# A change to a kernel

A Trainium2 kernel in raw Bass. Each change is traced through the code before it is run; then its result is given, and at the end why.

## The inputs

The reference program's inputs, by name, type and shape:

~~~text
x: float32 [4, 256, 256]
ctx_512: float32 [4, 256, 64]
L0_attn_Wq: float32 [256, 256]
L0_attn_Wk: float32 [256, 256]
L0_attn_Wv: float32 [256, 256]
L0_attn_Wo: float32 [256, 256]
L0_attn_rms_w: float32 [256]
L0_xattn_W_k: float32 [64, 64]
L0_xattn_b_k: float32 [64]
L0_xattn_ln_gamma: float32 [256]
L0_xattn_ln_beta: float32 [256]
L0_ffn_Wr: float32 [256, 8]
L0_ffn_We: float32 [8, 256, 256]
L0_ffn_be: float32 [8, 256]
~~~

## The kernel

This version passes the check below. Parts that the changes do not touch are left out, as marked.

~~~python
from contextlib import ExitStack
import numpy as np
import concourse.bass as bass
from concourse import mybir
F32 = mybir.dt.float32
F32R = mybir.dt.float32r
U32 = mybir.dt.uint32
ALU = mybir.AluOpType
ACT = mybir.ActivationFunctionType
AX_X = mybir.AxisListType.X
P = 128
B, T, D = 4, 256, 256
TILES = T // P
KC = D // P
# ... lines 15 to 20 stand in the diff
UNITS = TILES * E // 2
LN_EPS, RMS_EPS, SIM_EPS = 1e-5, 1e-5, 1e-6
SIM_SCALE = T ** -0.5
FRONT_STEPS, BACK_STEPS = 2, 14
C_IDENT = 0
C_COS = C_IDENT + P
C_SIN = C_COS + TILES * ROT
# ... lines 28 to 34 stand in the diff
    f = np.float32
    start = 2.0 ** (-2.0 ** (-(np.log2(H) - 3)))
    slopes = np.array([start * start ** i for i in range(H)], f)
    r = np.exp(-slopes.astype(np.float64))
    pos = np.arange(P)
    c = np.zeros((P, C_ALL), f)
    c[:, C_IDENT:C_IDENT + P] = np.eye(P, dtype=f)
    freq = (f(1.0 / 1024.0) ** np.linspace(0.0, 1.0, ROT, dtype=f)).astype(f)
    theta = (np.arange(T, dtype=f)[:, None] * freq[None, :]).astype(f).astype(np.float64)
    cos = np.cos(theta).reshape(TILES, P, ROT).transpose(1, 0, 2)
    sin = np.sin(theta).reshape(TILES, P, ROT).transpose(1, 0, 2)
    c[:, C_COS:C_SIN] = cos.reshape(P, -1)
    c[:, C_SIN:C_KDEC] = np.stack([sin, -sin], axis=2).reshape(P, -1)
    c[:, C_KDEC:C_QDEC] = r[None, :] ** (P - 1.0 - pos[:, None])
# ... lines 49 to 65 stand in the diff
    def begin(self, i):
        self.i, self.n = i, 0
    def tick(self):
        self.n += 1
        return 1
    def now(self):
        return self.i * self.each + self.n
def decoder_layer(nc, x, ctx, wq, wk, wv, wo, rms_w, w_k, b_k, ln_gamma, ln_beta, wr, we, be,
                  consts, decay, out):
    with ExitStack() as stack:
        def sb(name, shape, dt=F32):
            return stack.enter_context(nc.sbuf_tensor(name, shape, dt))
# ... lines 78 to 84 stand in the diff
        rms_col = sb("rms_col", [P, KC])
        w_ctx = sb("w_ctx", [DC, DC])
        w_ctxT = sb("w_ctxT", [DC, DC])
        b_ctx = sb("b_ctx", [DC, 1])
        gam = sb("gam", [P, T])
        bet = sb("bet", [P, T])
        w_r = sb("w_r", [P, KC, E])
        w_r_s = [sb(f"w_r_{n}", [P, KC, E], F32R) for n in ("hi", "lo")]
        w_e = sb("w_e", [P, KC, E * D])
        w_e_s = [sb(f"w_e_{n}", [P, KC, E * D], F32R) for n in ("hi", "lo")]
        b_e = sb("b_e", [E, D])
        nhalf = sb("nhalf", [P, 2])
        onescol = sb("onescol", [P, 1])
        ident = cst[:, C_IDENT:C_IDENT + P]
        xin = sb("xin", [P, TILES, D])
        xres = sb("xres", [P, TILES, D])
        cin = sb("cin", [P, TILES, DC])
        ctxT = sb("ctxT", [DC, T])
        kvT = sb("kvT", [DC, T])
        kv = sb("kv", [P, TILES, DC])
        stats = [sb(f"stats{n}", [P, TILES, 6]) for n in range(4)]
        mv = [sb(f"mv{n}", [P, TILES, 2]) for n in range(4)]
        ve = [sb(f"ve{n}", [P, TILES]) for n in range(4)]
        rs = [sb(f"rs{n}", [P, TILES]) for n in range(4)]
        norm = [sb(f"norm{n}", [P, TILES, D]) for n in range(3)]
        h1T = [sb(f"h1T_{n}", [P, KC, T], F32R) for n in ("hi", "lo")]
        qk = sb("qk", [P, TILES, 2 * D])
# ... lines 112 to 123 stand in the diff
        rms_rs = sb("rms_rs", [P, TILES])
        x1 = sb("x1", [P, TILES, D])
        pT = sb("pT", [P, KC, T])
        pkvT = sb("pkvT", [DC, T])
        sim_b = sb("sim_b", [P, TILES])
        z = sb("z", [P, TILES, T])
        zg = sb("zg", [P, TILES, T])
        zb = sb("zb", [P, TILES, T])
        zmax = sb("zmax", [P, TILES])
        nmax = sb("nmax", [P, TILES])
        ez = sb("ez", [P, TILES, T])
        esum = sb("esum", [P, TILES])
        rsum = sb("rsum", [P, TILES])
        x2 = sb("x2", [P, TILES, D])
        h3T = [sb(f"h3T_{n}", [P, KC, T], F32R) for n in ("hi", "lo")]
        lg = sb("lg", [P, TILES, E])
# ... lines 140 to 142 left out
        onehot = sb("onehot", [P, TOP, TILES, E])
# ... lines 144 to 147 left out
        gpart = sb("gpart", [P, TOP, TILES, E])
        gate = sb("gate", [P, TILES, E])
        gateT = sb("gateT", [E, T])
        acc = sb("acc", [P, TILES, D])
        outb = sb("outb", [P, TILES, D])
        bank = [stack.enter_context(nc.psum_tensor(f"bank{n}", [P, 512], F32)) for n in range(6)]
        ebank = [stack.enter_context(nc.psum_tensor(f"ebank{n}", [P, 512], F32)) for n in range(2)]
        s_x, s_ctx = sem("x_loaded"), sem("ctx_loaded")
        s_cst, s_dec, s_wqkv, s_wo, s_wx, s_gb, s_wr, s_be = (
            sem(f"{n}_loaded") for n in ("consts", "decay", "wqkv", "wo", "wctx", "gamma_beta", "wr", "be"))
        s_we = [sem(f"we{k}_loaded") for k in range(KC)]
        s_const = sem("pool_consts_ready")
        s_hi, s_lo = sem("weights_high_parts"), sem("weights_low_parts")
        s_wqkv_hi, s_wqkv_lo = sem("wqkv_high_parts"), sem("wqkv_low_parts")
        v_front, v_back = sem("vector_front_step"), sem("vector_back_step")
        s_wo_scaled = sem("wo_scaled")
        s_wctxT_ps, s_wctxT = sem("wctxT_in_psum"), sem("wctxT_ready")
        s_var = [sem(f"ln{n}_variance") for n in (1, 2, 3)]
        s_rstd = [sem(f"ln{n}_rstd") for n in (1, 2, 3)]
        s_norm = [sem(f"ln{n}_normalized") for n in (1, 2, 3)]
        s_nT_ps = [sem(f"ln{n}_transposed") for n in (1, 2, 3)]
        s_nT = [sem(f"ln{n}_T_on_sbuf") for n in (1, 2, 3)]
        s_nT_lo = [sem(f"ln{n}_T_low_part") for n in (1, 2, 3)]
# ... lines 171 to 177 stand in the diff
        s_ss, s_y = sem("square_sums"), sem("attention_projected")
        s_rms_var, s_rms_rstd, s_x1 = sem("rms_variance"), sem("rms_rstd"), sem("x1_ready")
        s_c_ps, s_c = sem("context_step_in_psum"), sem("context_step_on_sbuf")
        s_pk_ps, s_pk = sem("pkv_in_psum"), sem("pkv_on_sbuf")
        s_sim = sem("similarity_in_psum")
        s_sv, s_sr, s_sb = sem("sim_variance"), sem("sim_rstd"), sem("sim_shift")
        s_z, s_nm, s_ez, s_x2 = (sem("sim_normalized"), sem("sim_negmax"), sem("sim_exp"), sem("x2_ready"))
        s_lg, s_gd, s_ge, s_gate = sem("logits"), sem("gate_difference"), sem("gate_exp"), sem("gates_ready")
        s_gT_ps, s_gT, s_gb_ps, s_acc = (sem("gatesT_in_psum"), sem("gatesT_on_sbuf"),
                                         sem("expert_bias_in_psum"), sem("accumulator_ready"))
        s_ex, s_exd = sem("expert_pair_in_psum"), sem("expert_products_added")
        s_st0, s_st1 = sem("tile0_stored"), sem("tile1_stored")
# ... lines 190 to 196 left out
            body(B + 1, False, False, True)
        @block.sync
        def _(sp):
            def load_x(i):
                sp.dma_start(xin[:], x[i].rearrange("(t p) d -> p t d", p=P)).then_inc(s_x, 16)
# ... lines 202 to 208 stand in the diff
            def body(i, front, back, rest):
                if front and back:
                    sp.wait_ge(s_norm[0], TILES * i)
                    sp.wait_ge(s_xres, i)
# ... lines 213 to 220 stand in the diff
            sp.wait_ge(s_st0, 16 * B)
            sp.wait_ge(s_st1, 16 * B)
        @block.gpsimd
        def _(pool):
            nc.gpsimd.memset(nhalf[:], -0.5).then_inc(s_const, 1)
# ... lines 226 to 228 left out
            def rsqrt(dst, src, i, ready, done, each=1):
                pool.wait_ge(ready, each * (i + 1))
                nc.gpsimd.tensor_tensor(dst[:], src[:], nhalf[:], ALU.pow).then_inc(done, 1)
            def body(i, front, back, rest):
                if front:
                    rsqrt(rs[0], ve[0], i, s_var[0], s_rstd[0])
                if back:
                    rsqrt(rs[3], ve[3], i - 1, s_sv, s_sr)
                for t in range(TILES if front else 0):
                    pool.wait_ge(s_qk, TILES * i + t + 1)
                    v = qk[:, t, :].rearrange("p (h a r) -> p h a r", a=2, r=DH // 2)
                    for a in range(2):
                        at = C_SIN + (t * 2 + a) * ROT
# ... lines 242 to 255 stand in the diff
                        nc.gpsimd.tensor_tensor(w_e_s[1][:, c], w_e[:, c], w_e_s[0][:, c].bitcast(F32),
                                                ALU.subtract).then_inc(s_lo, 1)
                if front:
                    rsqrt(rms_rs, rms_ve, i, s_rms_var, s_rms_rstd, TILES)
                    rsqrt(rs[1], ve[1], i, s_var[1], s_rstd[1])
            passes(pool, body)
        @block.scalar
        def _(act):
            act.dma_start(cst[:], consts).then_inc(s_cst, 16)
            act.dma_start(cin[:], ctx[0].rearrange("(t p) d -> p t d", p=P)).then_inc(s_ctx, 16)
# ... lines 266 to 268 left out
            for c in range(KC):
# ... lines 270 to 275 left out
            act.copy(w_qkv_s[0][:], w_qkv[:]).then_inc(s_wqkv_hi, 1)
            act.wait_ge(s_wctxT_ps, 1)
            act.copy(w_ctxT[:], bank[5][0:DC, 0:DC]).then_inc(s_wctxT, 1)
            act.wait_ge(s_cst, 16)
            act.wait_ge(s_wx, 32)
            act.wait_ge(s_const, 3)
            def body(i, front, back, rest):
                j = i - 1
                def transposed(n, b, banks, dst):
                    for t in range(TILES):
# ... lines 286 to 306 stand in the diff
                    vp = vpad[:, t].rearrange("p (k a) n -> p k (a n)", a=2)
                    for a in range(2):
# ... lines 309 to 314 stand in the diff
                        act.activation(z[:, t], bank[4][:, t * T:(t + 1) * T], ACT.Identity, bias=sim_b[:, t:t + 1],
                                       scale=rs[3][:, t:t + 1]).then_inc(s_z, 1)
                if front:
# ... lines 318 to 337 stand in the diff
                    for c in range(KC):
# ... lines 339 to 345 stand in the diff
                    act.copy(gateT[:], ebank[1][0:E, 0:T]).then_inc(s_gT, 1)
                for t in range(TILES if front else 0):
                    act.wait_ge(s_at_ps, TILES * i + t + 1)
                    src = bank[t][:, 0:D].rearrange("p (g n) -> p g n", g=GROUPS)
                    act.activation(sqT[:, t], src, ACT.Square)
                    act.copy(attT[:, t], src).then_inc(s_at, 1)
            passes(act, body)
        @block.vector
        def _(dve):
            vf, vb = Count(FRONT_STEPS), Count(BACK_STEPS)
            def ln_stats(n, src, ready):
                for t in range(TILES):
                    nc.vector.bn_stats(stats[n][:, t, :], src(t))
                dve.drain()
                for t in range(TILES):
                    nc.vector.bn_aggr(mv[n][:, t, :], stats[n][:, t, :])
                dve.drain()
                nc.vector.tensor_scalar(ve[n][:], mv[n][:, :, 1], SIM_EPS if n == 3 else LN_EPS, None,
                                        ALU.add).then_inc(ready, 1)
            def ln_apply(n, src, b):
                dve.wait_ge(s_rstd[n], b + 1)
                for t in range(TILES):
                    nc.vector.tensor_scalar(norm[n][:, t, :], src[:, t, :], mv[n][:, t, 0:1], rs[n][:, t:t + 1],
                                            ALU.subtract, ALU.mult).then_inc(s_norm[n], 1)
            def low_parts(n, b, banks, dst):
                for t in range(TILES):
                    dve.wait_ge(s_nT[n], TILES * b + t + 1)
                    cols = slice(t * P, (t + 1) * P)
                    nc.vector.tensor_tensor(dst[1][:, :, cols], banks[t][:, 0:D].rearrange("p (c n) -> p c n", c=KC),
                                            dst[0][:, :, cols].bitcast(F32), ALU.subtract).then_inc(s_nT_lo[n], 1)
            def add_experts(b, u):
                t, q = divmod(u, E // 2)
                dve.wait_ge(s_ex, UNITS * b + u + 1)
                for k in range(2):
                    e = 2 * q + k
                    last = e == E - 1
                    if last and not (isinstance(b, int) and b == 0):
                        dve.wait_ge(s_st0 if t == 0 else s_st1, 16 * b)
                    nc.vector.scalar_tensor_tensor(
                        out=outb[:, t, :] if last else acc[:, t, :], in0=ebank[q % 2][:, k * D:(k + 1) * D],
                        scalar=gate[:, t, e:e + 1], in1=acc[:, t, :], op0=ALU.mult,
                        op1=ALU.add).then_inc(s_exd, 1)
                    if not last:
                        dve.wait_ge(s_exd, E * TILES * b + 2 * u + k + 1)
            def body(i, front, back, rest):
# ... lines 391 to 393 left out
                def rotate(t):
                    dve.wait_ge(s_qk, TILES * i + t + 1)
                    rows = qk[:, t, :].rearrange("p (h r) -> p h r", r=DH // 2)[:, :, 0:ROT]
                    cos = cst[:, C_COS + t * ROT:C_COS + (t + 1) * ROT].unsqueeze(1).to_broadcast([P, 4 * H, ROT])
                    ra = rot_a[:, t].rearrange("p h a r -> p (h a) r")
                    rb = rot_b[:, t].rearrange("p h a r -> p (h a) r")
                    nc.vector.tensor_tensor(ra, rows, cos, ALU.mult).then_inc(v_front, vf.tick())
                    dve.wait_ge(v_front, vf.now())
                    dve.wait_ge(s_rb, 2 * (TILES * i + t + 1))
                    nc.vector.tensor_tensor(rows, ra, rb, ALU.add).then_inc(s_rot, 1)
                def softmax_input(t):
                    dve.wait_ge(s_z, TILES * j + t + 1)
                    nc.vector.tensor_tensor(zg[:, t], z[:, t], gam[:], ALU.mult)
                    dve.drain()
                    nc.vector.tensor_tensor_reduce(out=zb[:, t], in0=zg[:, t], in1=bet[:], scale=1.0,
                                                   scalar=-3.0e38, op0=ALU.add, op1=ALU.max,
                                                   accum_out=zmax[:, t:t + 1]).then_inc(v_back, vb.tick())
                    dve.wait_ge(v_back, vb.now())
                    nc.vector.tensor_scalar(nmax[:, t:t + 1], zmax[:, t:t + 1], -1.0, None,
                                            ALU.mult).then_inc(s_nm, 1)
                def residual2(t):
                    dve.wait_ge(s_ez, TILES * j + t + 1)
                    nc.vector.reciprocal(rsum[:, t:t + 1], esum[:, t:t + 1]).then_inc(v_back, vb.tick())
                    dve.wait_ge(v_back, vb.now())
# ... lines 418 to 427 stand in the diff
                    dve.drain()
                    for t in range(TILES):
                        nc.vector.max(top[:, t, :], lg[:, t, :]).then_inc(v_back, vb.tick())
                    dve.wait_ge(v_back, vb.now())
                    nc.vector.tensor_tensor(gdiff[:], top[:, :, 1], top[:, :, 0], ALU.subtract).then_inc(s_gd, 1)
# ... lines 433 to 437 left out
                    iota = cst[:, C_IOTA:C_IOTA + E].unsqueeze(1).to_broadcast([P, TILES, E])
                    for k in range(TOP):
                        nc.vector.tensor_tensor(onehot[:, k], iota, idxf[:, :, k:k + 1].to_broadcast([P, TILES, E]),
# ... lines 441 to 446 left out
                    nc.vector.tensor_tensor(gw[:, 1, :], gexp[:], gw[:, 0, :], ALU.mult).then_inc(v_back, vb.tick())
                    dve.wait_ge(v_back, vb.now())
                    for k in range(TOP):
                        nc.vector.tensor_tensor(gpart[:, k], onehot[:, k],
                                                gw[:, k, :].unsqueeze(2).to_broadcast([P, TILES, E]),
                                                ALU.mult).then_inc(v_back, vb.tick())
                    dve.wait_ge(v_back, vb.now())
                    nc.vector.tensor_tensor(gate[:], gpart[:, 0], gpart[:, 1], ALU.add).then_inc(s_gate, 1)
                def late(u):
                    if rest:
                        add_experts(i - 2, u)
# ... lines 458 to 467 stand in the diff
                    nc.vector.tensor_tensor(w_qkv_s[1][:], w_qkv[:], w_qkv_s[0][:].bitcast(F32),
# ... lines 469 to 479 stand in the diff
                                                   op0=ALU.mult, op1=ALU.mult).then_inc(s_sb, 1)
                if front and not back:
                    dve.wait_ge(s_wo, 16 * (1 + KC))
                    for c in range(KC):
# ... lines 484 to 490 stand in the diff
                if front:
                    rotate(0)
# ... lines 493 to 533 stand in the diff
                        nc.vector.tensor_scalar(rms_ve[:, t:t + 1], bank[4 + t][:, 0:1], 1.0 / D, RMS_EPS,
                                                ALU.mult, ALU.add).then_inc(s_rms_var, 1)
                    dve.wait_ge(s_rms_rstd, i + 1)
                    dve.wait_ge(s_xres, i + 1)
                    for t in range(TILES):
                        dve.wait_ge(s_y, TILES * i + t + 1)
                        nc.vector.scalar_tensor_tensor(out=x1[:, t, :], in0=bank[2 + t][:, 0:D],
                                                       scalar=rms_rs[:, t:t + 1], in1=xres[:, t, :],
# ... lines 542 to 550 stand in the diff
                assert (not front or vf.n == vf.each) and (not back or vb.n == vb.each), (vf.n, vb.n)
            passes(dve, body)
        @block.tensor
        def _(pe):
            pe.wait_ge(s_cst, 16)
            pe.wait_ge(s_wx, 32)
            pe.transpose(bank[5][0:DC, 0:DC], w_ctx[:], ident[0:DC, 0:DC]).then_inc(s_wctxT_ps, 1)
            pe.wait_ge(s_wctxT, 1)
            def split_product(dst, a, b, a_cols, b_cols):
                parts = [(0, 0), (1, 0), (0, 1)]
                for n, (ka, kb) in enumerate(parts):
                    for c in range(KC):
                        mm = pe.matmul(dst, a[ka][:, c, a_cols], b[kb][:, c, b_cols],
                                       start=(n == 0 and c == 0), stop=(n == 2 and c == KC - 1))
                return mm
            def transposes(n, b, banks):
                for t in range(TILES):
                    pe.wait_ge(s_norm[n], TILES * b + t + 1)
                    for c in range(KC):
                        mm = pe.transpose(banks[t][:, c * P:(c + 1) * P], norm[n][:, t, c * P:(c + 1) * P], ident)
                    mm.then_inc(s_nT_ps[n], 1)
            def body(i, front, back, rest):
                j = i - 1
                first = isinstance(i, int) and i == 0
                def expert_unit(there, b, u):
                    if not there:
                        return
                    t, q = divmod(u, E // 2)
                    if u == 0:
                        pe.wait_ge(s_acc, b + 1)
                    elif u >= 2:
                        pe.wait_ge(s_exd, 2 * (UNITS * b + u - 1))
                    split_product(ebank[q % 2][:], h3T, w_e_s, slice(t * P, (t + 1) * P),
                                  slice(2 * q * D, 2 * (q + 1) * D)).then_inc(s_ex, 1)
                def qkv(t):
                    pe.wait_ge(s_nT_lo[0], TILES * i + t + 1)
                    cols = slice(t * P, (t + 1) * P)
                    split_product(bank[t][:], h1T, w_qkv_s, cols, slice(0, 2 * D))
                    pe.wait_ge(s_c, 3 * i + 1 + t)
                    split_product(bank[2 + t][:, 0:D], h1T, w_qkv_s, cols, slice(2 * D, 3 * D)).then_inc(s_qkv_ps, 1)
# ... lines 591 to 603 stand in the diff
                    else:
                        pe.wait_ge(s_qd, i + 1)
# ... lines 606 to 616 stand in the diff
                                mm = pe.matmul(bank[t][32 * q:32 * q + 32, g * P:(g + 1) * P],
                                               state[:, g, 32 * q:32 * q + 32], qd[:, g, :], start=False, stop=True)
                    mm.then_inc(s_at_ps, 1)
                def project(t):
                    pe.wait_ge(s_at, TILES * i + t + 1)
                    for g in range(GROUPS):
                        mm = pe.matmul(bank[4 + t][:, 0:1], sqT[:, t, g, :], onescol[:],
                                       start=(g == 0), stop=(g == GROUPS - 1))
                    mm.then_inc(s_ss, 1)
                    for g in range(GROUPS):
                        mm = pe.matmul(bank[2 + t][:, 0:D], attT[:, t, g, :], w_o[:, g, :],
                                       start=(g == 0), stop=(g == GROUPS - 1))
                    mm.then_inc(s_y, 1)
                def late(u):
                    expert_unit(rest, i - 2, u)
# ... lines 632 to 640 stand in the diff
                        pe.wait_ge(s_nT[1], TILES * j + t + 1)
                        for c in range(TILES):
                            mm = pe.matmul(bank[2 + t][0:DC, 0:P], kv[:, c, :], pT[:, c, t * P:(t + 1) * P],
                                           start=(c == 0), stop=(c == TILES - 1))
# ... lines 645 to 651 stand in the diff
                if back:
                    for t in range(TILES):
                        pe.wait_ge(s_pk, TILES * j + t + 1)
                        mm = pe.matmul(bank[4][:, t * T:(t + 1) * T], pkvT[:, t * P:(t + 1) * P], kvT[:], start=True, stop=True)
                    mm.then_inc(s_sim, 1)
                late(6)
                if front:
# ... lines 659 to 661 left out
                    pe.matmul(bank[5][0:DC, 0:T], w_ctxT[:], ctxT[:], start=True, stop=True).then_inc(s_c_ps, 1)
                    qkv(1)
                    for t in range(TILES):
                        mm = pe.transpose(bank[5][:, t * DC:(t + 1) * DC], kvT[:, t * P:(t + 1) * P], ident[0:DC, 0:DC])
                    mm.then_inc(s_c_ps, 1)
                    for t in range(TILES):
                        pe.wait_ge(s_rot, TILES * i + t + 1)
                        for b in range(2 * GROUPS):
                            mm = pe.transpose(bank[t][:, b * P:(b + 1) * P], qk[:, t, b * P:(b + 1) * P], ident)
# ... lines 671 to 677 stand in the diff
                        vg = vg.rearrange("p k (u n) -> p k u n", n=DH)[:, :, 0:4:3, :]
# ... lines 679 to 699 stand in the diff
                    for t in range(TILES):
# ... lines 701 to 707 stand in the diff
                        mm = pe.matmul(ebank[0][:, t * D:(t + 1) * D], gateT[:, t * P:(t + 1) * P], b_e[:],
# ... lines 709 to 722 stand in the diff
_INS = ["x", "ctx_512", "L0_attn_Wq", "L0_attn_Wk", "L0_attn_Wv", "L0_attn_Wo", "L0_attn_rms_w",
        "L0_xattn_W_k", "L0_xattn_b_k", "L0_xattn_ln_gamma", "L0_xattn_ln_beta",
        "L0_ffn_Wr", "L0_ffn_We", "L0_ffn_be"]
def kernel(**inputs):
    import concourse.bacc as _bacc
# ... lines 728 to 730 left out
    small, decay = shape_constants()
    named = [(name, inputs[name]) for name in _INS] + [("consts", small), ("decay", decay)]
    for name, value in named:
        a = np.ascontiguousarray(value)
        arrays[f"in_{name}"] = a
        args.append(nc.dram_tensor(f"in_{name}", a.shape, mybir.dt.from_np(a.dtype), kind="ExternalInput").ap())
    args.append(nc.dram_tensor("out_0", (B, T, D), F32, kind="ExternalOutput").ap())
# ... lines 738 to 740 left out
~~~

## The check

Each version is built for the chip and then run in the instruction-level simulator with its race detector on. The run must end, and the outputs must be finite and agree with the reference within bounds. A version can fail by a data race, a semaphore race, a deadlock, NaN or inf, wrong values, a read of memory that it has not written, or a refusal by the build. The simulator fills memory that was never written with NaN and refuses most reads of bytes that still belong to an earlier tile. The race detector takes semaphore waits and drains, with what follows from them, as order. Queue order serves between TensorE's matmuls and transposes, except in the row-tile case below; on another engine it does not order a compute instruction's write after an earlier compute instruction's read, whatever the distance. It also counts as data races, when nothing orders them, two engines on one PSUM bank and 32-partition quadrant, reads included; two matmuls from different row tiles of one tiling mode into one bank and quadrant; and two Pool instructions in which different Q7 cores both read or both write the same 16 partitions, the cores being counted from each operand's start partition. A wait on an engine's compute instruction covers its earlier compute instructions. Most reads of SBUF or PSUM bytes last written under another tensor's name are refused, padding included.

## Change 1, to the kernel above

~~~diff
--- before.py
+++ after.py
@@ -15,6 +15,7 @@
 H, DH = 16, 16
 GROUPS = H * DH // P
 PAIRS = 4
+QUADS = H // 4
 ROT = DH // 4
 DC = 64
 E, TOP = 8, 2
@@ -28,7 +29,7 @@
 C_KDEC = C_SIN + TILES * 2 * ROT
 C_QDEC = C_KDEC + H
 C_PAR = C_QDEC + GROUPS * P
-C_BLOCK = C_PAR + 2
+C_BLOCK = C_PAR + 4
 C_IOTA = C_BLOCK + P
 C_ALL = C_IOTA + E
 def shape_constants():
@@ -49,17 +50,12 @@
     head_of_row = np.arange(P) // DH
     for g in range(GROUPS):
         c[:, C_QDEC + g * P:C_QDEC + (g + 1) * P] = r[g * 8 + head_of_row][:, None] ** (pos[None, :] + 1.0)
-    c[:, C_PAR:C_BLOCK] = (head_of_row[:, None] % 2) == np.arange(2)[None, :]
+    c[:, C_PAR:C_BLOCK] = (head_of_row[:, None] % 4) == np.arange(4)[None, :]
     c[:, C_BLOCK:C_IOTA] = head_of_row[:, None] == head_of_row[None, :]
     c[:, C_IOTA:] = np.arange(E)[None, :]
     diff = pos[None, :] - pos[:, None]
-    decay = np.zeros((P, PAIRS, GROUPS, 2, P), f)
-    for j in range(PAIRS):
-        for g in range(GROUPS):
-            for par in range(2):
-                rh = r[g * 8 + j * 2 + par]
-                decay[:, j, g, par, :] = np.where(diff >= 0, rh ** np.maximum(diff, 0), 0.0)
-    return c, decay.reshape(P, PAIRS * GROUPS * 2 * P)
+    decay = np.where(diff[:, None, :] >= 0, r[None, :, None] ** np.maximum(diff, 0)[:, None, :], 0.0)
+    return c, decay.astype(f).reshape(P, H * P)
 class Count:
     def __init__(self, each):
         self.each, self.n, self.i = each, 0, 0
@@ -78,7 +74,7 @@
         def sem(name):
             return stack.enter_context(nc.semaphore(name))
         cst = sb("cst", [P, C_ALL])
-        dec = sb("dec", [P, PAIRS, 2 * GROUPS * P])
+        dec = sb("dec", [P, H, P])
         w_qkv = sb("w_qkv", [P, KC, 3 * D])
         w_qkv_s = [sb(f"w_qkv_{n}", [P, KC, 3 * D], F32R) for n in ("hi", "lo")]
         w_o = sb("w_o", [P, KC, D])
@@ -112,12 +108,12 @@
         rot_a = sb("rot_a", [P, TILES, 2 * H, 2, ROT])
         rot_b = sb("rot_b", [P, TILES, 2 * H, 2, ROT])
         vpad = sb("vpad", [P, TILES, H, 2 * DH])
-        qx = sb("qx", [P, TILES, GROUPS, 2, P])
+        qx = sb("qx", [P, TILES, GROUPS, 4, P])
         kT = sb("kT", [P, TILES, GROUPS, P])
         kd = sb("kd", [P, D])
         qd = sb("qd", [P, GROUPS, P])
         state = sb("state", [P, GROUPS, P])
-        probs = sb("probs", [P, TILES, PAIRS, 2 * GROUPS * P])
+        probs = sb("probs", [P, TILES, H, P])
         attT = sb("attT", [P, TILES, GROUPS, P])
         sqT = sb("sqT", [P, TILES, GROUPS, P])
         rms_ve = sb("rms_ve", [P, TILES])
@@ -171,7 +167,7 @@
         s_xres = sem("residual_copied")
         s_qkv_ps, s_qk, s_v = sem("qkv_in_psum"), sem("qk_on_sbuf"), sem("v_on_sbuf")
         s_rb, s_rot, s_kd = sem("rotary_cross_terms"), sem("rotated"), sem("k_decayed")
-        s_qkT_ps, s_qkT, s_qd = sem("qkT_in_psum"), sem("qkT_on_sbuf"), sem("q_decayed")
+        s_qkT_ps, s_kT, s_qkT, s_qd = sem("qkT_in_psum"), sem("kT_on_sbuf"), sem("qkT_on_sbuf"), sem("q_decayed")
         s_st_ps, s_st = sem("state_in_psum"), sem("state_masked")
         s_sc_ps, s_sc = sem("scores_in_psum"), sem("scores_decayed")
         s_at_ps, s_at = sem("attention_in_psum"), sem("attention_on_sbuf")
@@ -202,7 +198,7 @@
             load_x(0)
             for n, w in enumerate((wq, wk, wv)):
                 sp.dma_start(w_qkv[:, :, n * D:(n + 1) * D], w.rearrange("(c p) n -> p c n", p=P)).then_inc(s_wqkv, 16)
-            sp.dma_start(dec[:], decay.rearrange("p (j n) -> p j n", j=PAIRS)).then_inc(s_dec, 16)
+            sp.dma_start(dec[:], decay.rearrange("p (h n) -> p h n", h=H)).then_inc(s_dec, 16)
             for c in range(KC):
                 sp.dma_start(w_e[:, c].rearrange("p (e f) -> p e f", e=E),
                              we.rearrange("e (c p) f -> p c e f", p=P)[:, c]).then_inc(s_we[c], 16)
@@ -213,8 +209,9 @@
                     load_x(i)
                     sp.wait_ge(s_c_ps, 3 * (i - 1) + 1)
                     sp.dma_start(cin[:], ctx[i].rearrange("(t p) d -> p t d", p=P)).then_inc(s_ctx, 16)
-                for there, b, t, done in ((rest, i - 2, 1, s_st1), (back, i - 1, 0, s_st0)):
-                    if there:
+                for t, done in ((0, s_st0), (1, s_st1)):
+                    if rest:
+                        b = i - 2
                         sp.wait_ge(s_exd, E * (TILES * b + t + 1))
                         sp.dma_start(out[b].rearrange("(t p) d -> p t d", p=P)[:, t, :], outb[:, t, :]).then_inc(done, 16)
             passes(sp, body)
@@ -242,14 +239,14 @@
                         sin = cst[:, at:at + ROT].unsqueeze(1).to_broadcast([P, 2 * H, ROT])
                         nc.gpsimd.tensor_tensor(rot_b[:, t, :, a, :], v[:, :, 1 - a, 0:ROT], sin,
                                                 ALU.mult).then_inc(s_rb, 1)
-                if back:
-                    rsqrt(rs[2], ve[2], i - 1, s_var[2], s_rstd[2])
                 if front:
                     pool.wait_ge(s_rot, TILES * i + 1)
                     kdec = cst[:, C_KDEC:C_KDEC + H].unsqueeze(2).to_broadcast([P, H, DH])
                     nc.gpsimd.tensor_tensor(kd[:].rearrange("p (h d) -> p h d", h=H),
                                             qk[:, 0, D:].rearrange("p (h d) -> p h d", h=H), kdec,
                                             ALU.mult).then_inc(s_kd, 1)
+                if back:
+                    rsqrt(rs[2], ve[2], i - 1, s_var[2], s_rstd[2])
                 if front and not back:
                     for c in range(KC):
                         pool.wait_ge(s_hi, 1 + c + 1)
@@ -286,21 +283,6 @@
                         act.wait_ge(s_nT_ps[n], TILES * b + t + 1)
                         act.copy(dst[:, :, t * P:(t + 1) * P],
                                  banks[t][:, 0:D].rearrange("p (c n) -> p c n", c=KC)).then_inc(s_nT[n], 1)
-                if front:
-                    act.wait_ge(s_x, 16 * (i + 1))
-                    if back:
-                        act.wait_ge(s_x1, TILES * i)
-                    act.copy(xres[:], xin[:]).then_inc(s_xres, 1)
-                if back:
-                    transposed(1, j, bank[4:6], pT)
-                    for t in range(TILES):
-                        act.wait_ge(s_pk_ps, TILES * j + t + 1)
-                        act.activation(pkvT[:, t * P:(t + 1) * P], bank[2 + t][0:DC, 0:P], ACT.Copy,
-                                       scale=SIM_SCALE).then_inc(s_pk, 1)
-                if front:
-                    transposed(0, i, bank[0:2], h1T[0])
-                    act.wait_ge(s_c_ps, 3 * i + 1)
-                    act.copy(ctxT[:], bank[5][0:DC, 0:T]).then_inc(s_c, 1)
                 def values_queries_keys(t):
                     act.wait_ge(s_qkv_ps, TILES * i + t + 1)
                     act.copy(qk[:, t, :], bank[t][:]).then_inc(s_qk, 1)
@@ -309,6 +291,33 @@
                         o = nc.scalar.copy(vp[:, :, a * 48:a * 48 + DH],
                                            bank[2 + t][:, 0:D].rearrange("p (k a n) -> p k a n", a=2, n=DH)[:, :, a, :])
                     o.then_inc(s_v, 1)
+                def softmax_exp(t):
+                    act.wait_ge(s_nm, TILES * j + t + 1)
+                    act.activation(ez[:, t], zb[:, t], ACT.Exp, bias=nmax[:, t:t + 1],
+                                   accum_out=esum[:, t:t + 1]).then_inc(s_ez, 1)
+                def head_queries(t):
+                    act.wait_ge(s_qkT_ps, TILES * i + t + 1)
+                    act.copy(kT[:, t], bank[t][:, D:].rearrange("p (g n) -> p g n", g=GROUPS)).then_inc(s_kT, 1)
+                    for k in range(4):
+                        o = act.activation(qx[:, t, :, k, :], bank[t][:, 0:D].rearrange("p (g n) -> p g n", g=GROUPS),
+                                           ACT.Copy, scale=cst[:, C_PAR + k:C_PAR + k + 1])
+                    o.then_inc(s_qkT, 1)
+                if back:
+                    transposed(1, j, bank[4:6], pT)
+                if front:
+                    transposed(0, i, bank[0:2], h1T[0])
+                if back:
+                    for t in range(TILES):
+                        act.wait_ge(s_pk_ps, TILES * j + t + 1)
+                        act.activation(pkvT[:, t * P:(t + 1) * P], bank[2 + t][0:DC, 0:P], ACT.Copy,
+                                       scale=SIM_SCALE).then_inc(s_pk, 1)
+                if front:
+                    act.wait_ge(s_c_ps, 3 * i + 1)
+                    act.copy(ctxT[:], bank[5][0:DC, 0:T]).then_inc(s_c, 1)
+                    act.wait_ge(s_x, 16 * (i + 1))
+                    if back:
+                        act.wait_ge(s_x1, TILES * i)
+                    act.copy(xres[:], xin[:]).then_inc(s_xres, 1)
                 if back:
                     act.wait_ge(s_sb, i)
                     for t in range(TILES):
@@ -318,20 +327,17 @@
                     values_queries_keys(0)
                     act.wait_ge(s_c_ps, 3 * i + 2)
                     act.activation(kvT[:], bank[5][0:DC, 0:T], ACT.Identity, bias=b_ctx[:]).then_inc(s_c, 1)
+                for t in range(TILES if back else 0):
+                    softmax_exp(t)
+                if front:
                     values_queries_keys(1)
-                for t in range(TILES if back else 0):
-                    act.wait_ge(s_nm, TILES * j + t + 1)
-                    act.activation(ez[:, t], zb[:, t], ACT.Exp, bias=nmax[:, t:t + 1],
-                                   accum_out=esum[:, t:t + 1]).then_inc(s_ez, 1)
-                if front:
                     act.wait_ge(s_c_ps, 3 * i + 3)
                     act.copy(kv[:], bank[5][:, 0:TILES * DC].rearrange("p (t d) -> p t d", t=TILES)).then_inc(s_c, 1)
-                    for t in range(TILES):
-                        act.wait_ge(s_qkT_ps, TILES * i + t + 1)
-                        for par in range(2):
-                            act.activation(qx[:, t, :, par, :], bank[t][:, 0:D].rearrange("p (g n) -> p g n", g=GROUPS),
-                                           ACT.Copy, scale=cst[:, C_PAR + par:C_PAR + par + 1])
-                        act.copy(kT[:, t], bank[t][:, D:].rearrange("p (g n) -> p g n", g=GROUPS)).then_inc(s_qkT, 1)
+                    head_queries(0)
+                if back:
+                    transposed(2, j, ebank, h3T[0])
+                if front:
+                    head_queries(1)
                 if front and not back:
                     act.wait_ge(s_wr, 16)
                     act.copy(w_r_s[0][:], w_r[:]).then_inc(s_hi, 1)
@@ -339,7 +345,6 @@
                         act.wait_ge(s_we[c], 16)
                         act.copy(w_e_s[0][:, c], w_e[:, c]).then_inc(s_hi, 1)
                 if back:
-                    transposed(2, j, ebank, h3T[0])
                     act.wait_ge(s_gd, i)
                     act.activation(gexp[:], gdiff[:], ACT.Exp).then_inc(s_ge, 1)
                     act.wait_ge(s_gT_ps, i)
@@ -418,10 +423,11 @@
                     nc.vector.scalar_tensor_tensor(out=x2[:, t, :], in0=ez[:, t], scalar=rsum[:, t:t + 1],
                                                    in1=x1[:, t, :], op0=ALU.mult, op1=ALU.add).then_inc(s_x2, 1)
                 def decay_scores(t):
-                    for q in range(PAIRS):
-                        dve.wait_ge(s_sc_ps, PAIRS * (TILES * i + t) + q + 1)
-                        nc.vector.tensor_tensor(probs[:, t, q, :], bank[2 + q][:], dec[:, q, :],
-                                                ALU.mult).then_inc(s_sc, 1)
+                    for n in range(QUADS):
+                        dve.wait_ge(s_sc_ps, QUADS * (TILES * i + t) + n + 1)
+                        nc.vector.tensor_tensor(probs[:, t, 4 * n:4 * n + 4, :],
+                                                bank[2 + n][:].rearrange("p (h n) -> p h n", h=4),
+                                                dec[:, 4 * n:4 * n + 4, :], ALU.mult).then_inc(s_sc, 1)
                 def route():
                     dve.wait_ge(s_lg, i)
                     nc.vector.tensor_copy(lg[:], ebank[0][:, 0:TILES * E].rearrange("p (t e) -> p t e", e=E))
@@ -458,10 +464,11 @@
                 def soon(u):
                     if back:
                         add_experts(j, u)
-                late(4)
                 if front:
                     dve.wait_ge(s_x, 16 * (i + 1))
                     ln_stats(0, lambda t: xin[:, t, :], s_var[0])
+                late(4)
+                if front:
                     ln_apply(0, xin, i)
                 if front and not back:
                     dve.wait_ge(s_wqkv_hi, 1)
@@ -469,11 +476,12 @@
                                             ALU.subtract).then_inc(s_wqkv_lo, 1)
                     dve.wait_ge(s_cst, 16)
                 late(5)
+                if front:
+                    low_parts(0, i, bank[0:2], h1T)
                 if back:
                     dve.wait_ge(s_sim, i)
                     ln_stats(3, lambda t: bank[4][:, t * T:(t + 1) * T], s_sv)
-                if front:
-                    low_parts(0, i, bank[0:2], h1T)
+                late(6)
                 if back:
                     dve.wait_ge(s_sr, i)
                     nc.vector.scalar_tensor_tensor(out=sim_b[:], in0=mv[3][:, :, 0], scalar=-1.0, in1=rs[3][:],
@@ -484,7 +492,6 @@
                         nc.vector.tensor_scalar(w_o[:, c, :], w_o[:, c, :], rms_col[:, c:c + 1], None,
                                                 ALU.mult).then_inc(s_wo_scaled, 1)
                     dve.wait_ge(s_gb, 32)
-                late(6)
                 if back:
                     softmax_input(0)
                     softmax_input(1)
@@ -493,41 +500,43 @@
                 if back:
                     residual2(0)
                     residual2(1)
+                    dve.wait_ge(s_x2, TILES * i)
+                    ln_stats(2, lambda t: x2[:, t, :], s_var[2])
                 if front:
                     rotate(1)
                 late(7)
                 if back:
-                    dve.wait_ge(s_x2, TILES * i)
-                    ln_stats(2, lambda t: x2[:, t, :], s_var[2])
                     ln_apply(2, x2, j)
                 if front:
-                    dve.wait_ge(s_qkT, TILES * i + 2)
+                    dve.wait_ge(s_qkT_ps, TILES * i + 2)
+                    if back:
+                        dve.wait_ge(s_at_ps, TILES * i)
                     nc.vector.tensor_tensor(qd[:], bank[1][:, 0:D].rearrange("p (g n) -> p g n", g=GROUPS),
                                             cst[:, C_QDEC:C_QDEC + D].rearrange("p (g n) -> p g n", g=GROUPS),
                                             ALU.mult).then_inc(s_qd, 1)
+                    if not back:
+                        dve.wait_ge(s_dec, 16)
+                if back:
+                    low_parts(2, j, ebank, h3T)
+                if front:
+                    decay_scores(0)
                     dve.wait_ge(s_st_ps, i + 1)
                     nc.vector.tensor_tensor(state[:], bank[0][:, 0:D].rearrange("p (g n) -> p g n", g=GROUPS),
                                             cst[:, C_BLOCK:C_BLOCK + P].unsqueeze(1).to_broadcast([P, GROUPS, P]),
                                             ALU.mult).then_inc(s_st, 1)
-                if front:
-                    if not back:
-                        dve.wait_ge(s_dec, 16)
-                    decay_scores(0)
-                if back:
-                    low_parts(2, j, ebank, h3T)
+                if back:
                     route()
                 if front and not back:
                     dve.wait_ge(s_hi, 1)
                     nc.vector.tensor_tensor(w_r_s[1][:], w_r[:], w_r_s[0][:].bitcast(F32), ALU.subtract).then_inc(s_lo, 1)
+                if front:
+                    decay_scores(1)
                 if back:
                     dve.wait_ge(s_gb_ps, i)
                     nc.vector.tensor_tensor(acc[:], x2[:], ebank[0][:].rearrange("p (t n) -> p t n", t=TILES),
                                             ALU.add).then_inc(s_acc, 1)
                     dve.wait_ge(s_acc, i)
-                if front:
-                    decay_scores(1)
                 soon(0)
-                soon(1)
                 if front:
                     for t in range(TILES):
                         dve.wait_ge(s_ss, TILES * i + t + 1)
@@ -542,9 +551,10 @@
                                                        op0=ALU.mult, op1=ALU.add).then_inc(s_x1, 1)
                     dve.wait_ge(s_x1, TILES * i + 2)
                     ln_stats(1, lambda t: x1[:, t, :], s_var[1])
+                soon(1)
+                if front:
+                    ln_apply(1, x1, i)
                 soon(2)
-                if front:
-                    ln_apply(1, x1, i)
                 soon(3)
                 if not front and not back:
                     return
@@ -591,13 +601,13 @@
                 def scores(t):
                     pe.wait_ge(s_qkT, TILES * i + t + 1)
                     for g in range(GROUPS):
-                        for q in range(PAIRS):
-                            if g == 0 and t > 0:
-                                pe.wait_ge(s_sc, PAIRS * (TILES * i + t - 1) + q + 1)
-                            mm = pe.matmul(bank[2 + q][:, g * D:(g + 1) * D], kT[32 * q:32 * q + 32, t, g, :],
-                                           qx[32 * q:32 * q + 32, t, g, :, :], start=True, stop=True)
-                            if g == GROUPS - 1:
-                                mm.then_inc(s_sc_ps, 1)
+                        for half in range(2):
+                            n = 2 * g + half
+                            if t > 0:
+                                pe.wait_ge(s_sc, QUADS * (TILES * i + t - 1) + n + 1)
+                            rows = slice(64 * half, 64 * half + 64)
+                            pe.matmul(bank[2 + n][:], kT[rows, t, g, :], qx[rows, t, g, :, :],
+                                      start=True, stop=True).then_inc(s_sc_ps, 1)
                 def attend(t):
                     if t == 0:
                         pe.wait_ge(s_st, i + 1)
@@ -606,11 +616,11 @@
                     for g in range(GROUPS):
                         for par in range(2):
                             for q in range(PAIRS):
-                                if g == 0 and par == 0:
-                                    pe.wait_ge(s_sc, PAIRS * (TILES * i + t) + q + 1)
                                 h = g * 8 + q * 2 + par
+                                if h % 4 == 0:
+                                    pe.wait_ge(s_sc, QUADS * (TILES * i + t) + h // 4 + 1)
                                 mm = pe.matmul(bank[t][32 * q:32 * q + 32, g * P:(g + 1) * P], vpad[:, t, h, :],
-                                               probs[:, t, q, (2 * g + par) * P:(2 * g + par + 1) * P],
+                                               probs[:, t, h, :],
                                                start=(par == 0), stop=(par == 1 and t == 0))
                         if t == 1:
                             for q in range(PAIRS):
@@ -632,9 +642,11 @@
                 def soon(u):
                     expert_unit(back, j, u)
                 late(4)
+                late(5)
                 if back:
                     transposes(1, j, bank[4:6])
-                late(5)
+                if front:
+                    transposes(0, i, bank[0:2])
                 if back:
                     pe.wait_ge(s_c, 3 * i)
                     for t in range(TILES):
@@ -645,7 +657,6 @@
                         mm.then_inc(s_pk_ps, 1)
                 if front:
                     pe.wait_ge(s_ctx, 16 * (i + 1))
-                    transposes(0, i, bank[0:2])
                     for t in range(TILES):
                         mm = pe.transpose(bank[5][0:DC, t * P:(t + 1) * P], cin[:, t, :], ident)
                     mm.then_inc(s_c_ps, 1)
@@ -671,7 +682,22 @@
                         mm.then_inc(s_qkT_ps, 1)
                         if t == 0:
                             late(7)
-                    pe.wait_ge(s_qkT, TILES * i + 1)
+                else:
+                    late(7)
+                if back:
+                    if rest:
+                        pe.wait_ge(s_exd, 2 * UNITS * j)
+                    transposes(2, j, ebank)
+                if front:
+                    pe.wait_ge(s_c, 3 * i + 3)
+                    scores(0)
+                if back:
+                    pe.wait_ge(s_lo, 1 + KC)
+                    for t in range(TILES):
+                        pe.wait_ge(s_nT_lo[2], TILES * j + t + 1)
+                        mm = split_product(ebank[0][:, t * E:(t + 1) * E], h3T, w_r_s, slice(t * P, (t + 1) * P), slice(0, E))
+                    mm.then_inc(s_lg, 1)
+                if front:
                     pe.wait_ge(s_kd, i + 1)
                     for g in range(GROUPS):
                         vg = vpad[:, 0].rearrange("p (k a) n -> p k (a n)", a=2)[:, g * PAIRS:(g + 1) * PAIRS]
@@ -679,21 +705,8 @@
                         mm = pe.matmul(bank[0][:, g * P:(g + 1) * P], kd[:, g * P:(g + 1) * P], vg,
                                        start=True, stop=True)
                     mm.then_inc(s_st_ps, 1)
-                    pe.wait_ge(s_c, 3 * i + 3)
-                    scores(0)
-                else:
-                    late(7)
-                if back:
-                    pe.wait_ge(s_lo, 1 + KC)
-                    if rest:
-                        pe.wait_ge(s_exd, 2 * UNITS * j)
-                    transposes(2, j, ebank)
-                    for t in range(TILES):
-                        pe.wait_ge(s_nT_lo[2], TILES * j + t + 1)
-                        mm = split_product(ebank[0][:, t * E:(t + 1) * E], h3T, w_r_s, slice(t * P, (t + 1) * P), slice(0, E))
-                    mm.then_inc(s_lg, 1)
-                if front:
                     scores(1)
+                    attend(0)
                 if back:
                     pe.wait_ge(s_be, 16)
                     pe.wait_ge(s_gate, i)
@@ -701,7 +714,7 @@
                         mm = pe.transpose(ebank[1][0:E, t * P:(t + 1) * P], gate[:, t, :], ident)
                     mm.then_inc(s_gT_ps, 1)
                 if front:
-                    attend(0)
+                    attend(1)
                 if back:
                     pe.wait_ge(s_gT, i)
                     for t in range(TILES):
@@ -709,14 +722,12 @@
                                        start=True, stop=True)
                     mm.then_inc(s_gb_ps, 1)
                 if front:
-                    attend(1)
+                    pe.wait_ge(s_wo_scaled, KC)
+                    project(0)
                 soon(0)
+                if front:
+                    project(1)
                 soon(1)
-                if front:
-                    pe.wait_ge(s_wo_scaled, KC)
-                    pe.wait_ge(s_sc, PAIRS * TILES * (i + 1))
-                    project(0)
-                    project(1)
                 soon(2)
                 soon(3)
             passes(pe, body)
~~~

### Trace

1. Hunks in order.
- `QUADS = H // 4` is 4; `C_BLOCK = C_PAR + 4` widens `cst` by 2 columns; the parity mask becomes a mod-4 mask; `decay` becomes [P, H*P].
- `dec`, `probs` and `qx` are reshaped, and `qx` doubles. `s_kT` is new.
- SP: the dec load is by head; both tile stores move to `rest`, b = i-2.
- Pool: `rsqrt(rs[2]...)` moves behind the `kd` product.
- ACT: `xres`, `pkvT` and `ctxT` copies are reordered; `softmax_exp` and `head_queries` are new; `transposed(2...)` moves between the two `head_queries`.
- DVE: `decay_scores` works per quad, with late/soon shifts; the wait before `qd` changes; low_parts(2), decay_scores, state and route are reordered.
- PE: `scores` uses 64-row halves; `attend` waits per quad; transposes, state, lg, attend and project are reordered; two waits are dropped.

2. Are the new score values right? `scores`: n = 2g+half, rows 64*half to +63 of group g. Those rows hold heads 8g+4*half+0..3, that is 4n+k. `qx[..., k, :]` is scaled by `head_of_row % 4 == k`, so column block k of `bank[2 + n]` is head 4n+k. `decay_scores` multiplies by `dec[:, 4 * n:4 * n + 4, :]`, where `dec[:, h]` uses r[h]. `attend` reads `probs[:, t, h, :]` with h = g*8+q*2+par. The mapping agrees.

3. Sizes and legality. The output is 4*128 = 512 fp32, one bank, and the moving operand is 512 columns. K = 64 starts at partition 0 or 64, which are row-tile starts. `dec` and `probs` keep 2048 and 4096 elements per partition; `qx` grows by 4 KiB and `cst` by 8 bytes. The large printed tensors come to roughly 165 KiB, well under 208.

4. Do different row tiles meet in one bank? Banks 2 and 4 take row tile 0; banks 3 and 5 take row tile 64. Bank 5 was earlier written by the K=64 transposes of `kvT` at row 0, but `pe.wait_ge(s_c, 3 * i + 3)` precedes scores(0), and ACT's third `s_c` increment follows its read of those transposes. Ordered.

5. Dropped `pe.wait_ge(s_sc, PAIRS * TILES * (i + 1))` before `project`. attend(1) waits where `h % 4 == 0`: h = 0, 4, 8, 12 at par = 0, so n = 0..3, values up to QUADS*(2i+1)+4 = 8i+8. Every DVE read of banks 2 to 5 is covered before project writes them.

6. Dropped `pe.wait_ge(s_qkT, TILES * i + 1)` before the state product into `bank[0]`. scores(0), now ahead of it, waits on the same value, and `s_qkT` is put on the last `qx` activation, behind the `kT` copy. ACT's reads of bank 0 and its write of vpad tile 0 are therefore covered.

7. The DVE wait before `qd`. Old: `dve.wait_ge(s_qkT, TILES * i + 2)`. New: `dve.wait_ge(s_qkT_ps, TILES * i + 2)`, plus `s_at_ps` when back. The instruction then reads `bank[1][:, 0:D]`, all 128 partitions. Which other engine is on bank 1 then? ACT's head_queries(1) runs `act.wait_ge(s_qkT_ps, TILES * i + t + 1)`, also 2i+2, then `act.copy(kT[:, t], bank[t][:, D:]...)` and four activations from `bank[t][:, 0:D]` with t = 1. Both engines are released by the same PE increment.

8. Does anything order them indirectly? Pass i = 0: PE finishes the tile 1 transposes and `s_qkT_ps` reaches 2. ACT runs head_queries(0), then head_queries(1); its only waits there are on `s_qkT_ps`. DVE, after rotate(1), waits for `s_qkT_ps` 2 and issues `qd`. `s_qd` is waited on by PE in `attend`, not by ACT here; `s_qkT` is no longer waited on by DVE, and the printed code never waits on `s_kT`. So ACT's bank 1 reads and DVE's `qd` read have no edge either way.

9. In a middle pass, i = 2: ACT does transposed(2, 1, ebank) between its two `head_queries`. That waits on `s_nT_ps[2]`, which follows PE's transposes, which need DVE's ln_apply(2). In DVE program order `qd` comes after ln_apply(2), so the chain does not cover `qd`. The reverse direction has only `s_at_ps` 2i, which belongs to the previous pass. It is unordered again. The last front pass, i = 3, is the same.

10. Do two reads count? The PSUM page of the Trainium skill says that two engines on one bank and quadrant at once raise a collision, reads against reads included, with ScalarE and VectorE reads measured among them. The check states the same rule. The columns do not matter, so even the `kT` copy of the other half conflicts.

11. Could a deadlock come first? For PE in a full pass: transposes(0) needs ln_apply(0), which DVE issues after late(4); PE has issued units 4 and 5 by then, unit 5 needing only unit 3's additions. DVE's low_parts(0) needs ACT's transposed(0), behind transposed(1), which needs only last pass's norm. The `s_sim` wait follows pk copies that ACT issues after transposed(0). The lg product needs low_parts(2), which DVE issues before decay_scores(0) and before the state wait. scores(1) needs decay_scores(0), which precedes `s_st_ps` on DVE. No cycle.

12. Pool: `kd` waits for rotate(0), which DVE issues ahead of ln_apply(2)'s wait on `s_rstd[2]`, so moving rs[2] behind `kd` is harmless.

13. Stores: in pass i, soon(3) writes `outb` tile 0 of b = i-1 after `s_st0` reaches 16(i-1). SP stores tile 0 of i-2 in the same pass, once `s_exd` reaches 8*(2(i-2)+1), met in the previous pass. It closes.

14. `qd` overwrite: attend(1) of pass i-1 reads it, and `dve.wait_ge(s_at_ps, TILES * i)` covers that. The buffer is safe; the bank it reads from is not.

15. Weighing. Lines 190-196 and 659-661 are left out, but the deciding waits of head_queries and `qd` are printed in full. No build refusal or deadlock was found, and the arithmetic of the quads holds. The fault met first is the pair of unordered bank 1 reads, by ACT in head_queries(1) and by DVE for `qd`, already in pass 0 and on every schedule lacking an edge. The forecast is a data race of the PSUM bank kind.

Verdict before the run: it fails with a data race (chance of passing: 4 in 100).

### Result

The version failed with a data race.

~~~text
PsumBankConflict: PSUM bank conflict (core 0): Activation READ(bank1) and the earlier DVE READ(bank1) both use PSUM bank 1, partitions 0-31, and nothing orders them: the earlier instruction is DVE instruction #17 and engine Activation is only synchronized with DVE instructions through #16.
Prior Instruction I-486 : DVE TensorTensor wait:S[qkT_in_psum]>=2 out=[dt.float32@qd_set:[[256, 128], [1, 256]]] in=[dt.float32@bank1_set:[[512, 128], [1, 256]], dt.float32@cst_set+168:[[564, 128], [1, 256]]] op=AluOpType.mult  update:S[q_decayed]++1
Current Instruction I-254 : ACT TensorCopy wait:S[qkT_in_psum]>=2 out=[dt.float32@kT_set+256:[[512, 128], [1, 256]]] in=[dt.float32@bank1_set+256:[[512, 128], [1, 256]]]  update:S[kT_on_sbuf]++1
~~~

## Trying a fix

Step 7 found this fault: ACT I-254 is the `kT` copy of `head_queries(1)`, DVE I-486 is the `qd` product, and both wait only for `qkT_in_psum` 2. They read bank 1. The repair must order one after the other; waiting for `s_qkT`, raised by ACT's last bank 1 read in `head_queries(1)`, does that.

~~~diff
--- before.py
+++ after.py
@@ -509,5 +509,5 @@
                     ln_apply(2, x2, j)
                 if front:
-                    dve.wait_ge(s_qkT_ps, TILES * i + 2)
+                    dve.wait_ge(s_qkT, TILES * i + 2)
                     if back:
                         dve.wait_ge(s_at_ps, TILES * i)
~~~

`s_qkT` at 2i+2 covers the `kT` copy and all four `qx` activations of tile 1, so `qd` follows every ACT read of bank 1 in `head_queries(1)`. ACT's `transposed(2, j, ebank)` before `head_queries(1)` needs only `ln_apply(2)`, which DVE issues ahead of this wait, so no cycle forms. The kept `s_at_ps` wait protects `qd`. The main remaining risk is a second fault in the reordered passes that this early conflict hid. Chance of passing: 85 in 100.

The patched version passed the check.

The run confirms that the patch cures the fault; the patched version was not run on a chip. `qd` gives up its overlap with ACT's tile 1 reads. An ACT wait on `s_qd` before `head_queries(1)` would also order them. "Both wait only" fits pass 0; later DVE also waits on `s_at_ps`. "Needs only `ln_apply(2)`" is false: `pe.wait_ge(s_exd, 2 * UNITS * j)` also gates those transposes, met by DVE's `late(7)`, likewise ahead.

## Why change 1 failed

The rule that decides the case is that two engines on one PSUM bank and quadrant conflict even when both read; it stands in the PSUM page and in the check. Before the change, DVE's wait on `s_qkT` kept the two engines apart, since that count came with ACT's `kT` copy, then its last read of the transposes in `bank[t]`.

A chip could be harmed: the PSUM page measured ScalarE and VectorE reads colliding, with error 1004 and mostly wrong data when they overlap, disjoint columns included. No chip run was made here.

The trace in hindsight. The forecast was right. Steps 7 and 8 decided it, and the message names the pair that step 10 singled out.

Step 1 is false in "both tile stores move to `rest`, b = i-2": the tile 1 store already stood there as `(rest, i - 2, 1, s_st1)`, and only tile 0 moved from `back`, `i - 1`. Step 11 says that `transposed(1)` "needs only last pass's norm". That is false too: from pass 2 on, PE issues units 4 and 5 ahead of those transposes, and their waits on `s_exd` gate them as well. DVE made those additions in the pass before, so no cycle follows. The verdict rests on neither.

The later counts hold when recounted, among them 8i+8 in step 5 and 8*(2(i-2)+1) in step 13. The failing run settles only the bank 1 pair. The patched version passed with the quad scores, the dropped `s_sc` wait and the moved stores in place, which agrees with steps 2, 5 and 13, but no run tested any of those hunks alone.

To carry over. When a wait on another engine's evacuation of a PSUM bank is replaced by a wait on the matmul or transpose that filled it, check whether that engine still reads the bank: two reads of one bank and quadrant by ScalarE and VectorE need an order too, even on disjoint columns.
